# A change to a kernel

A Trainium2 kernel in raw Bass. Each change is traced through the code before it is run; then its result is given, and at the end why.

## The inputs

From the reference program:

~~~python
kernel_name = 'mk_flamingo_gated_d4_seqx_r4_c39a11'
~~~

The reference program's inputs, by name, type and shape:

~~~text
x: float32 [2, 1024, 256]
ctx_1024: float32 [2, 77, 256]
g_xattn: float32 [4]
g_ffn: float32 [4]
L0_ffn_w_gate: float32 [704, 256]
L0_ffn_w_up: float32 [704, 256]
L0_ffn_w_down: float32 [256, 704]
L1_xattn_Wq: float32 [256, 256]
L1_xattn_bq: float32 [256]
L1_xattn_Wk: float32 [256, 256]
L1_xattn_bk: float32 [256]
L1_xattn_Wv: float32 [256, 256]
L1_xattn_bv: float32 [256]
L1_xattn_We: float32 [256, 256]
L1_xattn_be: float32 [256]
L1_ffn_W1: float32 [256, 1024]
L1_ffn_b1: float32 [1024]
L1_ffn_W2: float32 [1024, 256]
L1_ffn_b2: float32 [256]
L2_xattn_ln_gamma: float32 [256]
L2_xattn_ln_beta: float32 [256]
L2_xattn_w_q: float32 [256, 1024]
L2_xattn_w_kv: float32 [256, 2048]
L2_xattn_w_out: float32 [1024, 256]
L2_xattn_b_out: float32 [256]
L2_xattn_gate: float32 [1]
L2_ffn_kernel: float32 [256, 256]
L2_ffn_bias: float32 [256]
L2_ffn_a: float32 [256, 16]
L2_ffn_b: float32 [16, 256]
L3_xattn_Wq: float32 [256, 256]
L3_xattn_bq: float32 [256]
L3_xattn_Wk: float32 [256, 256]
L3_xattn_bk: float32 [256]
L3_xattn_Wv: float32 [256, 256]
L3_xattn_bv: float32 [256]
L3_xattn_Wo: float32 [256, 256]
L3_xattn_bo: float32 [256]
L3_ffn_gate_w: float32 [16, 256]
L3_ffn_w_gate: float32 [16, 256, 128]
L3_ffn_w_up: float32 [16, 256, 128]
L3_ffn_w_down: float32 [16, 128, 256]
L3_ffn_sw_gate: float32 [256, 128]
L3_ffn_sw_up: float32 [256, 128]
L3_ffn_sw_down: float32 [128, 256]
~~~

## The kernel

This version passes the check below. Parts that the changes do not touch are left out, as marked.

~~~python
from contextlib import ExitStack
import concourse.bass as bass
from concourse import mybir
from concourse.alu_op_type import AluOpType as ALU
F32 = mybir.dt.float32
F32R = mybir.dt.float32r
BF16 = mybir.dt.bfloat16
I32 = mybir.dt.int32
ACT = mybir.ActivationFunctionType
AX_X = mybir.AxisListType.X
AX_XY = mybir.AxisListType.XY
RMAX = bass.bass_isa.ReduceOp.max
P = 128
D = 256
KD = D // P
B, S = 2, 1024
T = B * S // P
TB = T // B
SK = 77
H = 16
HK = H * SK
KT = -(-HK // P)
# ... lines 23 to 26 left out
FR = 88
NM1 = 1024 // P
NE = 16
EH = 128
G = 4
GT = T // G
MAGIC_INT = 1.5 * 2.0 ** 23
MAGIC_E2M1 = 1.5 * 2.0 ** 22
NUDGE = 1.0 - 2.0 ** -24
SCORE_BANKS = [(0, 6), (6, 12), (12, 16)]
PT_CHUNKS = [(0, 4), (4, 8), (8, 10)]
def tile_heads(t):
    return t * P // SK, min(H - 1, (t * P + P - 1) // SK)
class Count:
    def __init__(self, sem=None):
        self.sem, self.base, self.k, self.odd = sem, 0, 0, 0
    @property
    def n(self):
        return self.base + self.k
    def up(self):
        self.k += 1
        self.odd ^= 1
        return self.n
# ... lines 50 to 59 left out
def has(t):
    return not isinstance(t, int) or 0 <= t < T
def wait(eng, sem, value):
    if not (isinstance(value, int) and value <= 0):
        eng.wait_ge(sem, value)
def pipeline(eng, first, step, counts=(), last=T):
    for s in range(first, 4):
        step(s, s % 2)
    def pair(i):
        step(2 * i + 4, 0)
        step(2 * i + 5, 1)
    looped(eng, counts, (T - 6) // 2, pair)
    for s in range(T - 2, last + 1):
        step(s, s % 2)
def flamingo(nc, x_in, ctx_t, ctx_r, gates, tables, attn_in, bias_rows, fp4_in, ffn1_in, ffn2_in, moe_in,
             v_pairs, out):
    with ExitStack() as stack:
# ... lines 77 to 79 left out
        def sem(name):
            return enter(nc.semaphore(name))
        x = sb("x", [P, T * D])
        ident = sb("ident", [P, P])
        ones3 = sb("ones3", [96, P], BF16)
        sel = sb("sel", [96, NE, P], BF16)
        pmask = sb("pmask", [P, KT, 3])
# ... lines 87 to 92 left out
        brow = sb("brow", [96, 5 * D], BF16)
# ... lines 94 to 101 left out
        small = sb("small", [P, 64])
# ... lines 103 to 108 stand in the diff
        zone13, zone13_at = region("zone13", 10456)
        work, work_at = region("work", 8960)
        def carve(arena, at, shape, dt=F32, rows=P):
# ... lines 112 to 122 left out
            elif len(shape) == 3:
                ap = ap.rearrange("p (a b c) -> p a b c", a=shape[0], b=shape[1])
# ... lines 125 to 143 stand in the diff
        A[1] = carve(early, at, (KD, B * HK))
        wguT = carve(early, at, (KD, 2 * FI))
# ... lines 146 to 149 left out
        W1 = carve(early, at, (KD, 1024))
        W2 = carve(early, at, (NM1, D))
# ... lines 152 to 157 stand in the diff
        x_hi = rounded("x_hi", zone13_at, 0, [P, KD, T * P])
        x_lo = rounded("x_lo", zone13_at, KD * T * P, [P, KD, T * P])
        bank = [enter(nc.psum_tensor(f"bank{n}", [P, 512], F32)) for n in range(8)]
        ld = {n: sem(f"ld_{n}") for n in ("x", "const", "ctx", "gate", "bias", "a2", "a3", "a1", "fp4_gate", "fp4_up", "fp4_down", "gate_w", "w1",
# ... lines 162 to 165 left out
        def end_stage(eng, name):
            eng.drain().then_inc(stage_done, 1)
            nstage[name] = nstage.get(name, 0) + 1
            eng.wait_ge(stage_done, NENG * nstage[name])
# ... lines 170 to 176 stand in the diff
        def link(dve, instruction):
            instruction.then_inc(chain, 1)
            dve.wait_ge(chain, chain_n.up())
        def settle(eng, taken=vector_waits_taken):
            eng.sem_inc(taken, 1)
        def stage_sems(name, *names):
            return {n: sem(f"{name}_{n}") for n in names}
        FRONT = ("stat_ready", "rstd_ready", "xn_ready", "tr_filled", "tr_copied")
        set_s = stage_sems("setup", "dve_filled", "dve_read", "act_filled", "act_read", "hi_done", "kb_ready",
# ... lines 186 to 193 stand in the diff
               2: stage_sems("ffn2", *FRONT, "y_ready", "y_read"),
               3: stage_sems("moe", *FRONT, "gu_ready", "silu_done", "h_ready", "u_read", "y_ready", "y_read",
# ... lines 196 to 206 left out
        def ln_root(pool, t, slot, s):
            wait(pool, s["stat_ready"], t + 1)
            pool.tensor_tensor(rstd[:, slot:slot + 1], ve[:, slot:slot + 1], mhalf[:, 0:1],
                               ALU.pow).then_inc(s["rstd_ready"], 1)
# ... lines 211 to 214 left out
        def transposes(pe, s, tr, blocks, banks):
            wait(pe, s["tr_copied"], tr.n - 1)
            dst = bank[banks[tr.odd]]
            at = 0
            for src, rows in blocks:
                n = src.shape[0]
                last = pe.transpose(dst[0:rows, at:at + n], src, ident[0:n, 0:n])
                at += n
            last.then_inc(s["tr_filled"], 1)
            tr.up()
        def take(act, s, tr, dst, rows, cols, banks, shape=None):
            src = bank[banks[tr.odd]][0:rows, 0:cols]
            if shape:
                src = src.rearrange("p (a b) -> p a b", a=shape)
            act.wait_ge(s["tr_filled"], tr.up())
            act.copy(dst, src).then_inc(s["tr_copied"], 1)
        at = [0]
        xn = [carve(work, at, (D,)) for _ in range(2)]
        xnT = [carve(work, at, (KD, P)) for _ in range(2)]
        common = at[0]
# ... lines 235 to 241 stand in the diff
        hm = [carve(work, at, (FI,)) for _ in range(2)]
        hq = [carve(work, at, (FP,)) for _ in range(2)]
# ... lines 244 to 248 left out
        at = [2 * D]
# ... lines 250 to 255 left out
        at = [2 * D]
# ... lines 257 to 268 left out
        WIDTH = {1: 16, 2: 64, 3: 16}
        OUT_BANKS = {1: [(0, 16)], 2: SCORE_BANKS, 3: [(0, 16)]}
# ... lines 271 to 307 left out
        before, total = {}, 0
        for part, l in (("kv", 3), ("bias", 3), ("kv", 2), ("bias", 2), ("kv", 1), ("bias", 1)):
# ... lines 310 to 438 left out
        def setup_scalar(act, part, l):
# ... lines 440 to 451 left out
            if part == "A":
# ... lines 453 to 455 left out
                for m in range(KD):
                    a = by_batch(A[l][:, m, :])
                    for t in range(nt):
                        for c0, c1 in head_chunks(hpt):
                            n = c1 - c0
                            na += 1
                            src = by_batch(bank[4 + (na - 1) % 4][:, 0:n * B * SK])
# ... lines 463 to 467 left out
        def setup_pool(pool, l):
            b, e, nt, hpt = setup_buffers(l)
            pool.wait_ge(ld[f"vin{l}"], 16 * 4)
            vb = Vb[l].rearrange("p (b t s e) -> p b t s e", b=B, t=KT, s=3)
            for bb in range(B):
# ... lines 473 to 479 stand in the diff
            s = set_s
            sp.wait_ge(s["dve_read"], before["bias", l])
            for bb in range(B):
                sp.dma_start(v_pairs[l][bb * HK:(bb + 1) * HK, :].rearrange("(h k) e -> k h e", h=H),
                             b["v"][:, bb, :].rearrange("k (h e) -> k h e", h=H)).then_inc(ld[f"vout{l}"], 16)
# ... lines 485 to 500 left out
        def fp4_scale(dve, src, sc, inv, apply=True):
# ... lines 502 to 511 left out
        at = [0]
# ... lines 513 to 518 left out
        at = [0]
# ... lines 520 to 663 left out
        def gates_scalar(act):
            act.wait_ge(ld["gate"], 16)
            act.activation(tg[:], small[:, 16:25], ACT.Tanh).then_inc(q_s["tanh"], 1)
# ... lines 667 to 684 stand in the diff
            def step(t, p):
                if has(t):
                    pe.wait_ge(s["tr_copied"], tr.n)
                    wait(pe, s["exp_done"], t - 1)
# ... lines 689 to 720 left out
        def att0_vector(dve):
            s = a_s[0]
            def step(t, p):
# ... lines 724 to 731 left out
                if has(t - 1):
                    y = bank[6 + p]
                    dve.wait_ge(s["y_ready"], t)
                    link(dve, dve.reciprocal(small[:, 2:3], y[:, D:D + 1]))
                    link(dve, dve.tensor_tensor(small[:, 3:4], small[:, 2:3], tg[:, 0:1], ALU.mult))
                    dve.scalar_tensor_tensor(xt(t - 1), y[:, 0:D], small[:, 3:4], xt(t - 1), ALU.mult,
# ... lines 738 to 896 stand in the diff
        def ffn0_tensor(pe):
            s, tr = f_s[0], Count()
            def step(t, p):
                units = []
# ... lines 901 to 946 left out
        NH, NX = FI // QB, D // QB
# ... lines 948 to 1005 left out
        def group_transposes(pe, s, tr, t, j):
            pe.wait_ge(s["xn_ready"], t + 1)
            wait(pe, s["tr_copied"], tr.n)
            for k in range(KD):
                last = pe.transpose(bank[5][:, k * P:(k + 1) * P], xn[j % 2][:, k * P:(k + 1) * P], ident[:])
            last.then_inc(s["tr_filled"], 1)
            tr.up()
        def group_front_vector(dve, s, j, t0):
            if j < GT:
                ln_stats(dve, t0 + j, j, s)
# ... lines 1016 to 1033 stand in the diff
                for n, (w, a, k) in enumerate(passes):
# ... lines 1035 to 1041 stand in the diff
                w2 = slice(2048 + m * D, 2048 + (m + 1) * D)
# ... lines 1043 to 1048 left out
                if m == NM1 - 1:
                    for j in range(GT):
                        last = pe.matmul(bank[6 + j // 2][:, (j % 2) * D:(j % 2 + 1) * D], ones3[:],
                                         brow[:, D:2 * D], start=False, stop=True, skip_group_check=True)
                    last.then_inc(s["y_ready"], 1)
# ... lines 1054 to 1067 stand in the diff
            down(G - 1, NM1 - 1)
            end_stage(pe, "pe")
        def ffn1_scalar(act):
# ... lines 1071 to 1075 left out
            def unit(g, m):
                n = NM1 * g + m + 1
                wait(act, s["lo_done"], n - 2)
                act.wait_ge(s["h_ready"], n)
                act.activation(rf[m % 2], bank[m % 2][:], ACT.Relu, bias=b1c[:, m:m + 1]).then_inc(s["relu_done"], 1)
# ... lines 1081 to 1096 stand in the diff
            def side(g1, at, m):
                if m <= GT:
                    group_front_vector(dve, s, m, g1 * GT)
                if 2 <= m < GT + 2:
                    j = m - 2
                    cols = bass.ds(at + j * P, P)
# ... lines 1103 to 1111 left out
            def group(g, next_at, front, first=False):
                for m in range(NM1):
                    if front:
                        side(g + 1, next_at, m)
                    dve.wait_ge(s["hi_done"], NM1 * g + m + 1)
                    dve.tensor_tensor(r_lo[m % 2][:], rf[m % 2], r_hi[m % 2][:].bitcast(F32),
                                      ALU.subtract).then_inc(s["lo_done"], 1)
                    if m == 1 and not first:
                        residual(g - 1)
# ... lines 1121 to 1142 left out
        def ffn2_scalar(act):
            s, tr = f_s[2], Count()
            def step(t, p):
# ... lines 1146 to 1151 stand in the diff
            s = f_s[2]
            def step(t, p):
                if has(t + 1):
                    wait(dve, s["tr_filled"], t)
# ... lines 1156 to 1158 left out
                if has(t - 1):
                    dve.wait_ge(s["y_ready"], t)
                    dve.scalar_tensor_tensor(xt(t - 1), bank[7 - p][:, 0:D], tg[:, 6:7], xt(t - 1), ALU.mult,
                                             ALU.add).then_inc(s["y_read"], 1)
# ... lines 1163 to 1181 stand in the diff
                    passes = [(w, a, k) for w, a in ((gw_hi, x_hi), (gw_hi, x_lo), (gw_lo, x_hi)) for k in range(KD)]
# ... lines 1183 to 1195 left out
                if e == CT_AT:
                    pe.wait_ge(s["comb_ready"], g1 + 1)
                    pe.wait_ge(s["tr_copied"], tr.n)
                    for j in range(GT):
                        last = pe.transpose(bank[5][0:96, j * P:(j + 1) * P], comb[:, j, :], ident[:])
# ... lines 1201 to 1206 stand in the diff
                    passes = [(w, a, k) for w, a in ((ew_hi, x_hi), (ew_hi, x_lo), (ew_lo, x_hi)) for k in range(KD)]
# ... lines 1208 to 1215 left out
            def down(g, e):
                pe.wait_ge(s["h_ready"], NU * g + e + 1)
                if e == 0:
                    wait(pe, s["y_read"], GT * g)
                for j in range(GT):
                    for n, (h, w) in enumerate(((h_hi, ew_hi), (h_hi, ew_lo), (h_lo, ew_hi))):
                        last = pe.matmul(bank[6 + j // 2][:, (j % 2) * D:(j % 2 + 1) * D],
                                         h[slot(e)][:, j * P:(j + 1) * P], weights(w, e, 2),
                                         start=e == 0 and j % 2 == 0 and n == 0, stop=e == NE and n == 2,
                                         skip_group_check=True)
                if e == NE:
                    last.then_inc(s["y_ready"], 1)
# ... lines 1228 to 1252 left out
        def moe_scalar(act):
# ... lines 1254 to 1260 stand in the diff
                if e == LG_AT:
                    act.wait_ge(s["tr_filled"], tr.up())
                    act.copy(lgT, bank[5][0:NE, :]).then_inc(s["tr_copied"], 1)
# ... lines 1264 to 1273 left out
            def unit(g, e):
                n = NU * g + e + 1
                wait(act, s["h_done"], prev_unit(g, e))
                act.wait_ge(s["gu_ready"], n)
# ... lines 1278 to 1291 stand in the diff
        def moe_vector(dve):
            s = f_s[3]
            dve.memset(comb, 0.0)
            link(dve, dve.tensor_copy(gw_hi[:], gwT[:]))
# ... lines 1296 to 1302 stand in the diff
                                      x_hi[:, :, cols].bitcast(F32), ALU.subtract).then_inc(s["tr_copied"], 1)
# ... lines 1304 to 1315 left out
                if e == TOP_AT:
# ... lines 1317 to 1329 left out
                    for r in range(3):
                        last = dve.tensor_tensor(comb[:, :, 32 * r:32 * r + NE], rep,
# ... lines 1332 to 1363 left out
            def group(g, front, first=False):
                for e in range(NU):
                    unit(g, e, lambda: side(g + 1, e) if front else None)
                    if e == 1 and not first:
                        residual(g - 1)
# ... lines 1369 to 1375 left out
        def moe_pool_extra(pool):
            s = f_s[3]
            def extra(g):
                wait(pool, s["n2_ready"], g + 1)
                pool.tensor_tensor(small[:, 4:8], small[:, 0:4], mhalf[:], ALU.pow).then_inc(s["rn_ready"], 1)
            return extra
# ... lines 1382 to 1384 left out
        def _(sp):
# ... lines 1386 to 1409 left out
            for dst, src in ((k2, ffn2_in[0]), (la, ffn2_in[1]), (lb, ffn2_in[2])):
                sp.dma_start(dst, src).then_inc(ld["ffn2"], 16)
            sp.dma_start(wgr, moe_in[0]).then_inc(ld["gate_w"], 16)
            setup_sync(sp, 1)
            sp.dma_start(braw, bias_rows).then_inc(ld["bias"], 16)
# ... lines 1415 to 1424 stand in the diff
            sp.wait_ge(ld["x"], 32)
        @block.tensor
        def _(pe):
# ... lines 1428 to 1434 left out
            quantised_tensor(pe, "down")
# ... lines 1436 to 1490 left out
        def _(pool):
# ... lines 1492 to 1503 left out
# ... lines 1504 to 1516 stand in the diff
# ... lines 1517 to 1532 left out
    first = np.array([tile_heads(t)[0] for t in range(KT)])
    slot = pair // SK - first[:, None]
    pmask = ((slot[:, :, None] == np.arange(3)) & (pair[:, :, None] < HK)).transpose(1, 0, 2)
# ... lines 1536 to 1539 left out
    row = np.arange(P)
# ... lines 1541 to 1578 left out
    def experts_up(w, shared):
        every = np.concatenate([w, shared[None]])
        return every.reshape(NE + 1, KD, P, EH).transpose(2, 0, 1, 3).reshape(P, NE + 1, KD * EH)
    down = np.concatenate([i["L3_ffn_w_down"], i["L3_ffn_sw_down"][None]]).transpose(1, 0, 2)
    experts = np.concatenate([experts_up(i["L3_ffn_w_gate"], i["L3_ffn_sw_gate"]),
                              experts_up(i["L3_ffn_w_up"], i["L3_ffn_sw_up"]), down], axis=2)
    moe_in = [dram("gate_w_in", i["L3_ffn_gate_w"]), dram("experts_in", experts.reshape(P, -1))]
    x_in = dram("x_in", i["x"].reshape(B * S, D))
    v_pairs = {l: nc.dram_tensor(f"v_pairs{l}", (B * HK, e), F32, kind="Internal").ap()
# ... lines 1588 to 1593 left out
~~~

## The check

Each version is built for the chip and then run in the instruction-level simulator with its race detector on. The run must end, and the outputs must be finite and agree with the reference within bounds. A version can fail by a data race, a semaphore race, a deadlock, NaN or inf, wrong values, a read of memory that it has not written, or a refusal by the build. The simulator fills memory that was never written with NaN and refuses most reads of bytes that still belong to an earlier tile.

## Change 1, to the kernel above

~~~diff
--- before.py
+++ after.py
@@ -103,6 +103,7 @@
         def region(name, words):
             slab = sb(name, [P, words])
             return slab, nc.sbuf_base - 4 * words
+        LAST_SPLIT = 10
         EW = KD * EH * 2 + D
         early, early_at = region("early", 13376)
         zone2, zone2_at = region("zone2", (NE + 1) * EW)
@@ -125,19 +126,21 @@
             return ap
         def rounded(name, base, word, shape):
             return nc.alloc_sbuf_tensor_at(name, shape, F32R, offset=base + 4 * word)
+        VW = {1: 17, 2: 65, 3: 17}
         A, crow, Vb, Wo = {}, {}, {}, {}
         at = [0]
         A[2] = carve(zone2, at, (KD, B * HK))
         crow[2] = carve(zone2, at, (B * HK,), BF16, 96)
-        Vb[2] = carve(zone2, at, (B * KT * 3 * 65,))
+        wo_at = at[0]
         Wo[2] = carve(zone2, at, (8, D))
+        Vb[2] = carve(zone2, at, (B * KT * 3 * VW[2],))
         W2f = carve(zone2, at, (KD, D))
         zone2_used = at[0]
         at = [0]
         A[3] = carve(zone13, at, (KD, B * HK))
         for l in (1, 3):
             crow[l] = carve(zone13, at, (B * HK,), BF16, 96)
-            Vb[l] = carve(zone13, at, (B * KT * 3 * 17,))
+            Vb[l] = carve(zone13, at, (B * KT * 3 * VW[l],))
             Wo[l] = carve(zone13, at, (2, D))
         zone13_used = at[0]
         at = [0]
@@ -152,6 +155,28 @@
         w12_raw = early[:, FP4_END:FP4_END + 4096]
         w12_lo = rounded("w12_lo", early_at, FP4_END, [P, 4096])
         w12_hi = rounded("w12_hi", early_at, KD * B * HK, [P, 4096])
+        a2_raw = zone2[:, 0:KD * B * HK]
+        a2_lo = rounded("a2_lo", zone2_at, 0, [P, KD * B * HK])
+        a2_hi = rounded("a2_hi", early_at, 0, [P, KD * B * HK])
+        a3_raw = zone13[:, 0:KD * B * HK]
+        a3_lo = rounded("a3_lo", zone13_at, 0, [P, KD * B * HK])
+        a3_hi = rounded("a3_hi", zone2_at, 0, [P, KD * B * HK])
+        a1_raw = early[:, 0:KD * B * HK]
+        a1_lo = rounded("a1_lo", early_at, 0, [P, KD * B * HK])
+        A1_HI_AT = 5888
+        a1_hi = (rounded("a1_hi0", work_at, A1_HI_AT, [P, B * HK]),
+                 rounded("a1_hi1", early_at, KD * B * HK, [P, B * HK]))
+        A_PARTS = {1: ([(a1_hi[0], 0), (a1_hi[1], 0)], [(a1_lo, k * B * HK) for k in range(KD)]),
+                   2: tuple([(a, k * B * HK) for k in range(KD)] for a in (a2_hi, a2_lo)),
+                   3: tuple([(a, k * B * HK) for k in range(KD)] for a in (a3_hi, a3_lo))}
+        wo_raw = zone2[:, wo_at:wo_at + 8 * D]
+        wo_lo = rounded("wo_lo", zone2_at, wo_at, [P, 8 * D])
+        at = [KD * B * HK]
+        wo_hi = rounded("wo_hi", early_at, at[0], [P, 8 * D])
+        at[0] += 8 * D
+        onT_hi = rounded("onT_hi", early_at, at[0], [P, 8, P])
+        onT_lo = rounded("onT_lo", early_at, at[0] + 8 * P, [P, 8, P])
+        assert at[0] + 16 * P <= 13376
         ew_raw = early[:, 0:(NE + 1) * EW]
         ew_lo = rounded("ew_lo", early_at, 0, [P, (NE + 1) * EW])
         ew_hi = rounded("ew_hi", zone2_at, 0, [P, (NE + 1) * EW])
@@ -170,7 +195,11 @@
         vector_waits_taken = sem("vector_waits_taken")
         tensor_waits_taken = sem("tensor_waits_taken")
         pool_waits_taken = sem("pool_waits_taken")
-        w_hi_done = {1: sem("w12_hi_done"), 3: sem("experts_hi_done")}
+        w_hi_done = sem("w_hi_done")
+        w_lo_done = sem("w_lo_done")
+        HI_BEFORE = {"A1": 0, "W12": 4, "A2": 4 + 16, "Wo": 20 + T, "A3": 24 + T, "experts": 24 + 2 * T}
+        LO_BEFORE = {w: n - 2 for w, n in HI_BEFORE.items()}
+        a1_lo_by_vector = sem("a1_lo_by_vector")
         chain = sem("vector_chain")
         chain_n = Count(chain)
         pool_chain = sem("pool_chain")
@@ -186,8 +215,8 @@
                            "vp_zero", "vb_ready")
         q_s = stage_sems("fp4w", "m_ready", "pool_ready", "vector_ready", "misc", "amax", "gw",
                          "tanh", "bias_hi")
-        a_s = {l: stage_sems(f"att{l}", *FRONT, "s_ready", "s_read", "exp_done", "o_ready", "on_ready", "y_ready",
-                       "y_read") for l in range(4)}
+        a_s = {l: stage_sems(f"att{l}", *FRONT, "s_ready", "s_read", "exp_done", "y_ready", "y_read",
+                             *(("o_ready", "on_ready", "hi_done") if l else ())) for l in range(4)}
         f_s = {0: stage_sems("ffn0", *FRONT, "gu_ready", "silu_done", "h_done", "m_ready", "mx_ready", "hq_ready",
                        "y_ready", "y_read"),
                1: stage_sems("ffn1", *FRONT, "h_ready", "relu_done", "hi_done", "lo_done", "h_used", "x_hi_done", "y_ready", "y_read"),
@@ -235,7 +264,10 @@
         prob = [carve(work, at, (KT * P,)) for _ in range(2)]
         probT = carve(work, at, (KT, P))
         onorm = carve(work, at, (1024,))
-        onormT = carve(work, at, (8, P))
+        onormT = carve(work, [at[0] - 3 * D], (2, P))
+        assert at[0] <= A1_HI_AT and A1_HI_AT + B * HK <= 8960 - 2 * D
+        xT_hi = [rounded(f"xT_hi{k}", work_at, 2 * D + k * D, [P, KD, P]) for k in range(2)]
+        xT_lo = [rounded(f"xT_lo{k}", work_at, 8960 - 2 * D + k * D, [P, KD, P]) for k in range(2)]
         at = [common]
         sg = carve(work, at, (2, FI // 2))
         hy = [carve(work, at, (FI,)) for _ in range(2)]
@@ -473,7 +505,8 @@
                 for j in range(3):
                     pool.tensor_tensor(vb[:, bb, :, j, 0:e], b["vp"][:, bb * KT:(bb + 1) * KT, :],
                                        pmask[:, :, j:j + 1].to_broadcast([P, KT, e]), ALU.mult)
-                last = pool.tensor_tensor(vb[:, bb, :, :, e], pmask[:], pmask[:], ALU.mult)
+                for c in range(e, VW[l]):
+                    last = pool.tensor_tensor(vb[:, bb, :, :, c], pmask[:], pmask[:], ALU.mult)
             last.then_inc(set_s["vb_ready"], 1)
         def setup_sync(sp, l):
             b, e, nt, hpt = setup_buffers(l)
@@ -667,18 +700,34 @@
         def bias_scalar(act):
             act.wait_ge(ld["bias"], 16 * 2)
             act.copy(brow[:], braw).then_inc(q_s["bias_hi"], 1)
-        def weight_parts(l, n):
-            raw, hi, lo, width = {1: (w12_raw, w12_hi, w12_lo, 4096 // T), 3: (ew_raw, ew_hi, ew_lo, EW)}[l]
-            cols = bass.ds(n * width, width)
-            return raw[:, cols], hi[:, cols], lo[:, cols]
-        def split_scalar(act, l, n):
-            raw, hi, _ = weight_parts(l, n)
-            act.copy(hi, raw).then_inc(w_hi_done[l], 1)
-        def split_pool(pool, l, n):
-            raw, hi, lo = weight_parts(l, n)
-            wait(pool, w_hi_done[l], n + 1)
+        def expert_place(e):
+            return e + NE + 1 - LAST_SPLIT if not isinstance(e, int) or e < LAST_SPLIT else e - LAST_SPLIT
+        def weight_parts(w, n):
+            if w == "A1":
+                at, c = n % 2 * B * HK + n // 2 * HK, n // 2 * HK
+                return a1_raw[:, at:at + HK], a1_hi[n % 2][:, c:c + HK], a1_lo[:, at:at + HK]
+            if w == "W12" and n % 2 == 0:
+                return tuple(a[:, 0:2048].rearrange("p (a b) -> p a b", a=KD)[:, :, n // 2 * P:(n // 2 + 1) * P]
+                             for a in (w12_raw, w12_hi, w12_lo))
+            if w == "W12":
+                at, width = 2048 + n // 2 * D, D
+            elif w == "experts":
+                at, width = expert_place(n) * EW, EW
+            else:
+                width = 8 * D // 4 if w == "Wo" else KD * B * HK // T
+                at = n * width
+            return tuple(a[:, bass.ds(at, width)] for a in
+                         {"W12": (w12_raw, w12_hi, w12_lo), "A2": (a2_raw, a2_hi, a2_lo),
+                          "A3": (a3_raw, a3_hi, a3_lo), "Wo": (wo_raw, wo_hi, wo_lo),
+                          "experts": (ew_raw, ew_hi, ew_lo)}[w])
+        def split_scalar(act, w, n):
+            raw, hi, _ = weight_parts(w, n)
+            act.copy(hi, raw).then_inc(w_hi_done, 1)
+        def split_pool(pool, w, n):
+            raw, hi, lo = weight_parts(w, n)
+            pool.wait_ge(w_hi_done, HI_BEFORE[w] + n + 1)
             settle(pool, pool_waits_taken)
-            pool.tensor_tensor(lo, raw, hi.bitcast(F32), ALU.subtract)
+            pool.tensor_tensor(lo, raw, hi.bitcast(F32), ALU.subtract).then_inc(w_lo_done, 1)
         TR34 = (3, 4)
         def att0_tensor(pe):
             s, tr = a_s[0], Count()
@@ -738,159 +787,196 @@
                                              ALU.add).then_inc(s["y_read"], 1)
             pipeline(dve, -2, step, [(chain_n, 8)])
             end_stage(dve, "dve")
-        def roots_pool(pool, s):
-            l = {a_s[n]["rstd_ready"]: n for n in (1, 3)}.get(s["rstd_ready"])
-            split = l is not None
-            for t in range(2 if split else 0):
-                ln_root(pool, t, t, s)
-            with pool.Fori(1 if split else 0, T // 2) as i:
+        def roots_pool(pool, s, behind=None, start=0, pieces=0, between=()):
+            first = 2 if between else start // 2 + 1 if behind else 0
+            for t in range(2 * first):
+                ln_root(pool, t, t % 2, s)
+                for w, n in between[t - 1:t] if t else ():
+                    split_pool(pool, w, n)
+            for w, n in between[2 * first - 1:] if between else ():
+                split_pool(pool, w, n)
+            with pool.Fori(first, T // 2) as i:
                 for p in range(2):
                     ln_root(pool, 2 * i + p, p, s)
-                if split:
+                if behind:
                     for p in range(2):
-                        split_pool(pool, l, 2 * i + p - 2)
-            for n in range(T - 2, {1: T, 3: NE + 1}[l]) if split else ():
-                split_pool(pool, l, n)
+                        split_pool(pool, behind, 2 * i + p - start - 2)
+            for n in range(T - start - 2, pieces) if behind else ():
+                split_pool(pool, behind, n)
             end_stage(pool, "pool")
+        def three(a, b):
+            return (a[0], b[0]), (a[0], b[1]), (a[1], b[0])
+        def value_items(l):
+            return [(g, k, max(tile_heads(k)[0], h0), min(tile_heads(k)[1], h1 - 1))
+                    for g, (h0, h1) in enumerate(OUT_BANKS[l]) for k in range(KT)
+                    if max(tile_heads(k)[0], h0) <= min(tile_heads(k)[1], h1 - 1)]
         def att_tensor(pe, l):
             s, tr = a_s[l], Count()
-            e = WIDTH[l]
-            nt = H * e // P
-            ob = OUT_BANKS[l]
-            no = len(ob)
-            ot_units = max(1, nt // 4)
-            v_cols = KT * 3 * (e + 1)
-            row = {1: 0, 2: 2, 3: 4}[l]
+            no, nt, vw = len(OUT_BANKS[l]), H * WIDTH[l] // P, VW[l]
+            on_units, row = max(1, nt // 4), {1: 0, 2: 2, 3: 4}[l]
+            def scores(t, p, j):
+                h0, h1 = SCORE_BANKS[j]
+                wait(pe, s["s_read"], 3 * t - 2 + j)
+                n, col = (h1 - h0) * SK, (t // TB) * HK + h0 * SK
+                dst = bank[j][:, 0:n]
+                for i, (x_, a) in enumerate(three((xT_hi[p], xT_lo[p]), A_PARTS[l])):
+                    for k in range(KD):
+                        pe.matmul(dst, x_[:, k, :], a[k][0][:, bass.ds(col + a[k][1], n)],
+                                  start=i == 0 and k == 0, stop=False)
+                pe.matmul(dst, ones3[:], crow[l][:, bass.ds(col, n)], start=False, stop=True).then_inc(s["s_ready"], 1)
+            def project(t, unit):
+                pe.wait_ge(s["tr_copied"], unit)
+                wait(pe, s["y_read"], t - 2)
+                for k in range(nt):
+                    for i, (o, w) in enumerate(three((onT_hi, onT_lo), (wo_hi, wo_lo)) if l == 2 else ((onormT, Wo[l]),)):
+                        pe.matmul(bank[7][:, 0:D], o[:, k, :], w[:, k * D:(k + 1) * D] if l == 2 else w[:, k, :],
+                                  start=k == 0 and i == 0, stop=False)
+                pe.matmul(bank[7][:, 0:D], ones3[:], brow[:, row * D:(row + 1) * D], start=False,
+                          stop=True).then_inc(s["y_ready"], 1)
+            def values(t, p, units):
+                v0 = ((t - 1) // TB) * KT * 3 * vw
+                chunks = 0
+                for g, k, a, z in value_items(l):
+                    mine = [w[1] for w in value_items(l) if w[0] == g]
+                    h0, a0 = OUT_BANKS[l][g][0], tile_heads(k)[0]
+                    if k == mine[0]:
+                        wait(pe, s["on_ready"], no * (t - 1) + g - 1)
+                    if k // 4 == chunks:
+                        pe.wait_ge(s["tr_copied"], units[chunks])
+                        chunks += 1
+                    dst = bank[5 + (g + 1 - p) % 2][:, (a - h0) * vw:(z + 1 - h0) * vw]
+                    last = pe.matmul(dst, probT[:, k, :],
+                                     Vb[l][:, bass.ds(v0 + (k * 3 + a - a0) * vw, (z - a + 1) * vw)],
+                                     start=k == mine[0], stop=k == mine[-1], skip_group_check=True)
+                    if k == mine[-1]:
+                        last.then_inc(s["o_ready"], 1)
             def step(t, p):
+                if l == 1 and isinstance(t, int) and t in (0, 3):
+                    pe.wait_ge(*((a1_lo_by_vector, 2) if t == 0 else (w_lo_done, 2)))
                 if has(t):
                     pe.wait_ge(s["tr_copied"], tr.n)
-                    for j, (h0, h1) in enumerate(SCORE_BANKS):
-                        wait(pe, s["s_read"], 3 * t - 2 + j)
-                        n, col = (h1 - h0) * SK, (t // TB) * HK + h0 * SK
-                        dst = bank[j][:, 0:n]
-                        for k in range(KD):
-                            pe.matmul(dst, xnT[p][:, k, :], A[l][:, k, bass.ds(col, n)], start=k == 0, stop=False)
-                        pe.matmul(dst, ones3[:], crow[l][:, bass.ds(col, n)], start=False,
-                                  stop=True).then_inc(s["s_ready"], 1)
+                    scores(t, p, 0)
                 if has(t - 2):
-                    for u in range(ot_units):
+                    for u in range(on_units):
                         n = min(4, nt)
                         pe.wait_ge(s["on_ready"], no * (t - 2) + (1 if no == 1 else 2 + u))
-                        transposes(pe, s, tr, [(onorm[:, k * P:(k + 1) * P], P) for k in range(n * u, n * u + n)],
+                        transposes(pe, s, tr, [(onorm[:, k * P:(k + 1) * P], P) for k in range(n * u, n * u + n)], TR34)
+                    on_unit = tr.n
+                units = []
+                for j in range(3):
+                    if has(t) and j < 2:
+                        scores(t, p, j + 1)
+                    if has(t - 1):
+                        if j == 0:
+                            pe.wait_ge(s["exp_done"], t)
+                        transposes(pe, s, tr, [(prob[1 - p][:, k * P:(k + 1) * P], P) for k in range(*PT_CHUNKS[j])],
                                    TR34)
-                    ot_unit = tr.n
-                units = []
-                if has(t - 1):
-                    pe.wait_ge(s["exp_done"], t)
-                    for c0, c1 in PT_CHUNKS:
-                        transposes(pe, s, tr, [(prob[1 - p][:, k * P:(k + 1) * P], P) for k in range(c0, c1)], TR34)
                         units.append(tr.n)
-                        if len(units) == 2:
-                            if has(t - 2):
-                                project(t, ot_unit)
-                            values(t, 0, units, p)
-                elif has(t - 2):
-                    project(t, ot_unit)
                 if has(t + 1):
                     pe.wait_ge(s["xn_ready"], t + 2)
                     transposes(pe, s, tr, [(xn[1 - p][:, k * P:(k + 1) * P], P) for k in range(KD)], TR34)
+                if l == 2 and isinstance(t, int) and t == 2:
+                    pe.wait_ge(w_lo_done, LO_BEFORE["Wo"] + 4)
+                if has(t - 2):
+                    project(t, on_unit)
                 if has(t - 1):
-                    values(t, 1, units, p)
-            def project(t, ot_unit):
-                pe.wait_ge(s["tr_copied"], ot_unit)
-                wait(pe, s["y_read"], t - 2)
-                for k in range(nt):
-                    pe.matmul(bank[7][:, 0:D], onormT[:, k, :], Wo[l][:, k, :], start=k == 0, stop=False)
-                pe.matmul(bank[7][:, 0:D], ones3[:], brow[:, row * D:(row + 1) * D], start=False,
-                          stop=True).then_inc(s["y_ready"], 1)
-            def values(t, part, units, p):
-                v0 = ((t - 1) // TB) * v_cols
-                work_list = []
-                for g, (h0, h1) in enumerate(ob):
-                    for k in range(KT):
-                        a, z = tile_heads(k)
-                        a2, z2 = max(a, h0), min(z, h1 - 1)
-                        if a2 <= z2:
-                            work_list.append((g, k, a2, z2, a))
-                first_half = [w for w in work_list if w[1] < 4 and (no == 1 or w[0] == 0)]
-                items = first_half if part == 0 else [w for w in work_list if w not in first_half]
-                for g, k, a, z, a0 in items:
-                    mine = [w for w in work_list if w[0] == g]
-                    h0 = ob[g][0]
-                    if mine[0][1] == k:
-                        wait(pe, s["on_ready"], no * (t - 1) + g - 1)
-                    unit = [n for n, (c0, c1) in enumerate(PT_CHUNKS) if c0 <= k < c1][0]
-                    pe.wait_ge(s["tr_copied"], units[unit])
-                    odd = (g + (1 - p)) % 2
-                    dst = bank[5 + odd][:, (a - h0) * (e + 1):(z + 1 - h0) * (e + 1)]
-                    last = pe.matmul(dst, probT[:, k, :],
-                                     Vb[l][:, bass.ds(v0 + (k * 3 + a - a0) * (e + 1), (z - a + 1) * (e + 1))],
-                                     start=mine[0][1] == k, stop=mine[-1][1] == k, skip_group_check=True)
-                    if mine[-1][1] == k:
-                        last.then_inc(s["o_ready"], 1)
-            pipeline(pe, -1, step, [(tr, 2 * (4 + ot_units))], T + 1)
+                    values(t, p, units)
+            pipeline(pe, -1, step, [(tr, 2 * (4 + on_units))], T + 1)
             end_stage(pe, "pe")
         def att_scalar(act, l):
             s, tr = a_s[l], Count()
-            nt = H * WIDTH[l] // P
-            ot_units = max(1, nt // 4)
+            on_units = max(1, H * WIDTH[l] // P // 4)
+            def take_high(dst, n):
+                src = bank[TR34[tr.odd]][:, 0:n * P].rearrange("p (a b) -> p a b", a=n)
+                act.wait_ge(s["tr_filled"], tr.up())
+                act.copy(dst, src).then_inc(s["hi_done"], 1)
             def step(t, p):
-                if has(t - 2):
-                    for u in range(ot_units):
-                        n = min(4, nt)
-                        take(act, s, tr, onormT[:, n * u:n * u + n, :], P, n * P, TR34, n)
+                if l == 1 and isinstance(t, int) and t == -1:
+                    for n in range(2):
+                        split_scalar(act, "A1", n)
+                if has(t - 2) and l == 2:
+                    for u in range(on_units):
+                        take_high(onT_hi[:, 4 * u:4 * u + 4, :], 4)
+                elif has(t - 2):
+                    take(act, s, tr, onormT, P, 2 * P, TR34, 2)
                 if has(t - 1):
+                    if has(t - 2) and l == 2:
+                        act.wait_ge(s["tr_copied"], tr.n)
                     for c0, c1 in PT_CHUNKS:
                         take(act, s, tr, probT[:, c0:c1, :], P, (c1 - c0) * P, TR34, c1 - c0)
                 if has(t + 1):
-                    take(act, s, tr, xnT[1 - p], P, D, TR34, KD)
+                    take_high(xT_hi[1 - p][:], KD)
+                if isinstance(t, int) and t == -1:
+                    for w, n in {1: [("A1", 2), ("A1", 3)], 2: [("Wo", n) for n in range(4)], 3: []}[l]:
+                        split_scalar(act, w, n)
                 if has(t):
                     act.wait_ge(s["s_read"], 3 * t + 3)
                     act.activation(prob[p][:, 0:HK], prob[p][:, 0:HK], ACT.Exp).then_inc(s["exp_done"], 1)
-                    if l in w_hi_done:
-                        split_scalar(act, l, t)
-            if l in w_hi_done:
-                act.wait_ge(*{1: (ld["w1"], 32), 3: (ld["moe"], 16)}[l])
-            pipeline(act, -1, step, [(tr, 2 * (4 + ot_units))], T + 1)
+                if l == 3 and (not isinstance(t, int) or 4 <= t < 14):
+                    split_scalar(act, "experts", t - 4)
             if l == 3:
-                split_scalar(act, l, NE)
+                act.wait_ge(ld["moe"], 16)
+            pipeline(act, -1, step, [(tr, 2 * (4 + on_units))], T + 1)
             end_stage(act, "act")
         def att_vector(dve, l):
-            s = a_s[l]
-            e = WIDTH[l]
-            ob = OUT_BANKS[l]
-            no = len(ob)
+            s, tr, his = a_s[l], Count(), Count()
+            e, no, vw = WIDTH[l], len(OUT_BANKS[l]), VW[l]
+            on_units = max(1, H * e // P // 4)
             gate = {1: tg[:, 1:2], 2: tg2[:], 3: tg[:, 3:4]}[l]
-            mx = small[:, 32:48]
-            rs = small[:, 48:64]
+            mx, rs = small[:, 32:48], small[:, 48:64]
+            def take_low(dst, hi, n):
+                src = bank[TR34[tr.odd]][:, 0:n * P].rearrange("p (a b) -> p a b", a=n)
+                tr.up()
+                dve.wait_ge(s["hi_done"], his.up())
+                dve.tensor_tensor(dst, src, hi.bitcast(F32), ALU.subtract).then_inc(s["tr_copied"], 1)
             def step(t, p):
+                def shift(j):
+                    h0, h1 = SCORE_BANKS[j]
+                    n = h1 - h0
+                    sc = bank[j][:, 0:n * SK].rearrange("p (h k) -> p h k", h=n)
+                    dve.wait_ge(s["s_ready"], 3 * t + j + 1)
+                    link(dve, dve.tensor_reduce(mx[:, h0:h1], sc, AX_X, ALU.max))
+                    dve.tensor_tensor(prob[p][:, h0 * SK:h1 * SK].rearrange("p (h k) -> p h k", h=n), sc,
+                                      mx[:, h0:h1, None].to_broadcast([P, n, SK]),
+                                      ALU.subtract).then_inc(s["s_read"], 1)
                 if has(t):
-                    for j, (h0, h1) in enumerate(SCORE_BANKS):
-                        n = h1 - h0
-                        sc = bank[j][:, 0:n * SK].rearrange("p (h k) -> p h k", h=n)
-                        dve.wait_ge(s["s_ready"], 3 * t + j + 1)
-                        link(dve, dve.tensor_reduce(mx[:, h0:h1], sc, AX_X, ALU.max))
-                        dve.tensor_tensor(prob[p][:, h0 * SK:h1 * SK].rearrange("p (h k) -> p h k", h=n), sc,
-                                          mx[:, h0:h1, None].to_broadcast([P, n, SK]),
-                                          ALU.subtract).then_inc(s["s_read"], 1)
+                    shift(0)
+                if has(t - 2) and l != 2:
+                    tr.up()
+                elif has(t - 2):
+                    for u in range(on_units):
+                        take_low(onT_lo[:, 4 * u:4 * u + 4, :], onT_hi[:, 4 * u:4 * u + 4, :], 4)
+                for j in range(3 if has(t - 1) else 0):
+                    tr.up()
+                if has(t):
+                    shift(1)
                 if has(t + 1):
                     ln_apply(dve, t + 1, 1 - p, s, xn[1 - p]).then_inc(s["xn_ready"], 1)
+                if has(t):
+                    shift(2)
                 if has(t + 2):
                     ln_stats(dve, t + 2, p, s, twice=l == 2)
+                if l == 1 and isinstance(t, int) and t == -1:
+                    for n in range(2):
+                        raw, hi, lo = weight_parts("A1", n)
+                        dve.wait_ge(w_hi_done, n + 1)
+                        dve.tensor_tensor(lo, raw, hi.bitcast(F32), ALU.subtract).then_inc(a1_lo_by_vector, 1)
+                if has(t + 1):
+                    take_low(xT_lo[1 - p][:], xT_hi[1 - p][:], KD)
                 if has(t - 2):
                     dve.wait_ge(s["y_ready"], t - 1)
                     dve.scalar_tensor_tensor(xt(t - 2), bank[7][:, 0:D], gate, xt(t - 2), ALU.mult,
                                              ALU.add).then_inc(s["y_read"], 1)
                 if has(t - 1):
-                    for g, (h0, h1) in enumerate(ob):
+                    for g, (h0, h1) in enumerate(OUT_BANKS[l]):
                         n = h1 - h0
-                        o = bank[5 + (g + 1 - p) % 2][:, 0:n * (e + 1)].rearrange("p (h e) -> p h e", h=n)
+                        o = bank[5 + (g + 1 - p) % 2][:, 0:n * vw].rearrange("p (h e) -> p h e", h=n)
                         dve.wait_ge(s["o_ready"], no * (t - 1) + g + 1)
                         link(dve, dve.reciprocal(rs[:, h0:h1], o[:, :, e]))
                         dve.tensor_tensor(onorm[:, h0 * e:h1 * e].rearrange("p (h e) -> p h e", h=n), o[:, :, 0:e],
                                           rs[:, h0:h1, None].to_broadcast([P, n, e]),
                                           ALU.mult).then_inc(s["on_ready"], 1)
-            pipeline(dve, -2, step, [(chain_n, 2 * (3 + 2 + no))], T + 1)
+            pipeline(dve, -2, step, [(tr, 2 * (4 + on_units)), (his, 6 if l == 2 else 2), (chain_n, 2 * (3 + 2 + no))], T + 1)
             end_stage(dve, "dve")
         HALF = FI // 2
         TR45 = (4, 5)
@@ -1016,18 +1102,29 @@
             if j > 0:
                 t = t0 + j - 1
                 ln_apply(dve, t, j - 1, s, xn[(j - 1) % 2]).then_inc(s["xn_ready"], 1)
-        def roots_groups(pool, s, extra=None):
-            with pool.Fori(0, G) as g:
+        def roots_groups(pool, s, extra=None, pieces=(), start=0):
+            for t in range(2 * GT):
+                ln_root(pool, t, t % GT, s)
+                for w, n in pieces[2 * (t - start):2 * (t - start) + 2] if t >= start else ():
+                    split_pool(pool, w, n)
+                if extra and t % GT == GT - 1:
+                    extra(t // GT)
+            with pool.Fori(2, G) as g:
                 for j in range(GT):
                     ln_root(pool, g * GT + j, j, s)
                 if extra:
                     extra(g)
+            if not extra:
+                for n in range(T):
+                    split_pool(pool, "A2", n)
             end_stage(pool, "pool")
         def ffn1_tensor(pe):
             s, tr = f_s[1], Count()
             for j in range(GT):
                 group_transposes(pe, s, tr, j, j)
-            def up(g, at, m):
+            def up(g, at, m, first=False):
+                if first:
+                    pe.wait_ge(w_lo_done, LO_BEFORE["W12"] + 2 * m + 1)
                 wait(pe, s["relu_done"], NM1 * g + m - 1)
                 passes = [(w, a, k) for w, a in ((w12_hi, xg_hi), (w12_hi, xg_lo), (w12_lo, xg_hi))
                           for k in range(KD)]
@@ -1035,7 +1132,9 @@
                     last = pe.matmul(bank[m % 2][:], w[:, k * 1024 + m * P:k * 1024 + (m + 1) * P],
                                      a[:, k, bass.ds(at, 512)], start=n == 0, stop=n == len(passes) - 1)
                 last.then_inc(s["h_ready"], 1)
-            def down(g, m):
+            def down(g, m, first=False):
+                if first:
+                    pe.wait_ge(w_lo_done, LO_BEFORE["W12"] + 2 * m + 2)
                 pe.wait_ge(s["lo_done"], NM1 * g + m + 1)
                 if m == 0:
                     wait(pe, s["y_read"], GT * g)
@@ -1054,14 +1153,15 @@
             def group(g, at, front, first=False):
                 pe.wait_ge(s["tr_copied"], tr.n)
                 for m in range(NM1):
-                    up(g, at, m)
+                    up(g, at, m, first)
                     if m >= 2:
-                        down(g, m - 2)
+                        down(g, m - 2, first)
                     elif not first:
                         down(g - 1, NM1 - 2 + m)
                     if front and 0 < m <= GT:
                         group_transposes(pe, s, tr, g * GT + GT + m - 1, m - 1)
             group(0, 0, True, True)
+            pe.wait_ge(w_lo_done, LO_BEFORE["W12"] + 2 * NM1)
             looped(pe, [(tr, GT)], G - 2, lambda i: group(i + 1, i * -512 + 512, True))
             group(G - 1, (G - 1) % 2 * 512, False)
             down(G - 1, NM1 - 2)
@@ -1081,16 +1181,23 @@
                 wait(act, s["h_used"], n - 2)
                 act.wait_ge(s["relu_done"], n)
                 act.copy(r_hi[m % 2][:], rf[m % 2]).then_inc(s["hi_done"], 1)
-            def group(g, next_at, front):
+            def group(g, next_at, front, pieces=()):
                 for m in range(NM1):
                     unit(g, m)
                     if front and 0 < m <= GT:
                         take_tile(next_at, m - 1)
+                    for n in pieces[m:m + 1]:
+                        split_scalar(act, "A2", n)
+            act.wait_ge(ld["w1"], 32)
+            for n in range(NM1):
+                split_scalar(act, "W12", n)
             for j in range(GT):
                 take_tile(0, j)
-            group(0, 512, True)
+            for n in range(NM1, 2 * NM1):
+                split_scalar(act, "W12", n)
+            group(0, 512, True, range(NM1))
             looped(act, [(tr, GT)], G - 2, lambda i: group(i + 1, i * 512, True))
-            group(G - 1, None, False)
+            group(G - 1, None, False, range(NM1, 2 * NM1))
             end_stage(act, "act")
         def ffn1_vector(dve):
             s = f_s[1]
@@ -1146,6 +1253,8 @@
                 if has(t + 1):
                     wait(act, s["y_ready"], t)
                     take(act, s, tr, xnT[1 - p], P, D, TR34, KD)
+                if has(t):
+                    split_scalar(act, "A3", t)
             pipeline(act, -1, step, [(tr, 2)])
             end_stage(act, "act")
         def ffn2_vector(dve):
@@ -1163,19 +1272,19 @@
             pipeline(dve, -2, step, [(chain_n, 4)])
             end_stage(dve, "dve")
         NU = NE + 1
-        XT_AT, LG_AT, BT_AT, Z_AT, SIG_AT, TOP_AT, CT_AT, SPLIT_AT = range(1, 5), 6, 8, 9, 9, 10, 12, 13
+        XT_AT, LG_AT, BT_AT, Z_AT, SIG_AT, TOP_AT, CT_AT, SPLIT_AT = range(2, 6), 7, 9, 10, 10, 11, 13, 14
         def prev_unit(g, e):
             return NU * g + e + 1 - (1 if e == 0 else 3 if e == 1 else 2)
         def slot(e):
             return 2 if e == NE else e % 2
         def weights(part, e, which, k=0):
-            at = e * EW + which * KD * EH
+            at = expert_place(e) * EW + which * KD * EH
             return part[:, at:at + D] if which == 2 else part[:, at + k * EH:at + (k + 1) * EH]
         def moe_tensor(pe):
             s, tr = f_s[3], Count()
             def side(g1, e):
                 if e in XT_AT:
-                    group_transposes(pe, s, tr, g1 * GT + e - 1, e - 1)
+                    group_transposes(pe, s, tr, g1 * GT + e - 2, e - 2)
                 if e == LG_AT:
                     pe.wait_ge(s["tr_copied"], tr.n)
                     cols = bass.ds(g1 * 512, 512)
@@ -1201,6 +1310,8 @@
                     last.then_inc(s["tr_filled"], 1)
                     tr.up()
             def gate_up(g, e):
+                if isinstance(g, int) and g == 0 and e >= LAST_SPLIT:
+                    pe.wait_ge(w_lo_done, LO_BEFORE["experts"] + e + 1)
                 cols = bass.ds(g * 512, 512)
                 for which, freed in ((0, "silu_done"), (1, "u_read")):
                     wait(pe, s[freed], prev_unit(g, e))
@@ -1254,7 +1365,7 @@
             s, tr = f_s[3], Count()
             def side(g1, e):
                 if e in XT_AT:
-                    t = g1 * GT + e - 1
+                    t = g1 * GT + e - 2
                     act.wait_ge(s["tr_filled"], tr.up())
                     act.copy(x_hi[:, :, bass.ds(t * P, P)], bank[5][:, 0:D].rearrange("p (a b) -> p a b", a=KD)
                              ).then_inc(s["x_hi_done"], 1)
@@ -1278,14 +1389,16 @@
                 act.activation(esg[e % 2], bank[e % 2][:], ACT.Silu).then_inc(s["silu_done"], 1)
                 act.wait_ge(s["h_done"], n)
                 act.copy(h_hi[slot(e)][:], hf[e % 2]).then_inc(s["hi_done"], 1)
-            def group(g, front):
+            def group(g, front, first=False):
                 for e in range(NU):
                     unit(g, e)
                     if front:
                         side(g + 1, e)
+                    if first and e < NU - LAST_SPLIT:
+                        split_scalar(act, "experts", LAST_SPLIT + e)
             for e in range(NU):
                 side(0, e)
-            group(0, True)
+            group(0, True, True)
             looped(act, [(tr, 7)], G - 2, lambda i: group(i + 1, True))
             group(G - 1, False)
             end_stage(act, "act")
@@ -1296,7 +1409,7 @@
             dve.tensor_tensor(gw_lo[:], gwT[:], gw_hi[:].bitcast(F32), ALU.subtract).then_inc(s["gw_ready"], 1)
             def side(g1, e):
                 if e - 1 in XT_AT:
-                    t = g1 * GT + e - 2
+                    t = g1 * GT + e - 3
                     cols = bass.ds(t * P, P)
                     dve.wait_ge(s["x_hi_done"], t + 1)
                     dve.tensor_tensor(x_lo[:, :, cols], bank[5][:, 0:D].rearrange("p (a b) -> p a b", a=KD),
@@ -1415,10 +1528,10 @@
             end_stage(sp, "sp")
             sp.dma_start(W1, ffn1_in[0]).then_inc(ld["w1"], 16)
             sp.dma_start(W2, ffn1_in[1]).then_inc(ld["w1"], 16)
-            for _ in range(4):
+            for _ in range(5):
                 end_stage(sp, "sp")
             sp.dma_start(ew_raw, moe_in[1]).then_inc(ld["moe"], 16)
-            for _ in range(4):
+            for _ in range(3):
                 end_stage(sp, "sp")
             sp.dma_start(out.rearrange("(t p) d -> p t d", p=P),
                          x[:].rearrange("p (t d) -> p t d", t=T)).then_inc(ld["x"], 16)
@@ -1504,13 +1617,14 @@
             roots_pool(pool, a_s[0])
             ffn0_pool(pool)
             zero_pads(pool)
-            roots_pool(pool, a_s[1])
-            roots_groups(pool, f_s[1])
+            roots_pool(pool, a_s[1], between=[("A1", 2), ("A1", 3)])
+            roots_groups(pool, f_s[1], pieces=[("W12", n) for n in range(2 * NM1)])
             zero_pads(pool)
-            roots_pool(pool, a_s[2])
-            roots_pool(pool, f_s[2])
-            roots_pool(pool, a_s[3])
-            roots_groups(pool, f_s[3], moe_pool_extra(pool))
+            roots_pool(pool, a_s[2], between=[("Wo", n) for n in range(4)])
+            roots_pool(pool, f_s[2], "A3", 0, T)
+            roots_pool(pool, a_s[3], "experts", 4, LAST_SPLIT)
+            roots_groups(pool, f_s[3], moe_pool_extra(pool),
+                         [("experts", n) for n in range(LAST_SPLIT, NE + 1)], GT)
 def kernel(**inputs):
     import numpy as np
     import concourse.bacc as bacc
~~~

### Trace

1. Hunks in the diff's order.
- LAST_SPLIT = 10.
- VW table (17/65/17). Wo[2] moves ahead of Vb[2], and wo_at is recorded.
- New fp32r views: a2/a3/a1 hi and lo, wo hi and lo, onT hi and lo.
- One w_hi_done and one w_lo_done, with HI_BEFORE/LO_BEFORE; a1_lo_by_vector; att sems gain hi_done.
- onormT shrinks into the tail of onorm; xT_hi/xT_lo are placed in work.
- Vb ones-columns loop.
- expert_place, weight_parts, split_scalar, split_pool.
- roots_pool, att_tensor, att_scalar, att_vector rewritten (banks 0-7).
- roots_groups, ffn1 tensor and scalar: W12 and A2 splits.
- ffn2_scalar: A3 splits.
- MoE: side units shift by one, weights() uses expert_place, new wait in gate_up, scalar splits in group 0.
- SP: the expert DMA moves one stage later.
- Pool call list.

2. Counts, with T=16. HI_BEFORE is A1 0, W12 4, A2 20, Wo 36, A3 40, experts 56. Scalar issues 4, 16, 16, 4, 16, 17 copies in that order, so the bases match. The vector engine subtracts A1 pieces 0 and 1 and counts them on a1_lo_by_vector, hence the -2 in LO_BEFORE. These close.

3. Places. KD\*B\*HK = 4928 words. a2_hi is early 0..4928, wo_hi 4928..6976, onT_hi to 8000, onT_lo to 9024, under the asserted 13376. In work, xn, xnT, prob, probT and onorm give 512+512+2560+1280+1024 = 5888, equal to A1_HI_AT; a1_hi[0] ends at 8352 and xT_lo starts at 8448. onormT takes words 5120..5376, inside onorm's 4864..5888; layers 1 and 3 use only 256 words of onorm, to 5120. Closed.

4. Could the expert DMA land on a2_hi or wo_hi? `ew_raw` is early 0..13056. SP now passes five end_stage calls after W1 instead of four, and 5+3 equals the old 4+4. The fifth is att2, the last reader of early. Closed.

5. Attention, tr_copied with two incrementers. In layer 2 scalar copies onT_hi, vector's `take_low` increments tr_copied, and scalar does `act.wait_ge(s["tr_copied"], tr.n)` before the probT copies. The xT unit's low part is counted by vector, and PE waits `tr_copied >= tr.n` at the next step before new transposes. The increments stay ordered.

6. Attention progress at a middle trip. PE: scores 0, onorm transposes, scores 1, the first prob transposes, scores 2, the other prob transposes, xn transposes, project, values. Vector: shift 0, low parts of onT, shift 1, ln_apply, shift 2, stats, low part of xT, residual, normalise. The prob transposes need the onT low parts, which follow only shift 0. The xn transposes need ln_apply, which follows shift 1. project for t-2 precedes values, and vector reads y before o. No cycle.

7. Pool `between` in att2: first=2. Roots 0..3 are interleaved with Wo pieces 0,1,2, then piece 3. Root 3 needs stats 3, given by vector at t=1; PE's wait for 34+4 is at t=2. Closed. In att1, A1 piece 3 follows root 2, whose stats come at t=0; PE waits at t=3. Closed.

8. ffn1: pool does root t, then W12 pieces 2t and 2t+1. PE up(0,4) needs piece 8, behind root 4, whose stats come from vector's side at m=0. up(0,7) needs piece 14, behind root 7, stats at m=3. Down m waits for piece 2m+1. Scalar never waits on these lows. Closed.

9. A3 in ffn2: a3_hi is zone2 0..4928, A2's old place, past att2. W2f lies past that range. roots_pool(…, "A3", 0, T): first=1, Fori gives n=0..13, the tail gives 14 and 15. Closed.

10. Experts in att3. Scalar splits n=t-4 for t=4..13, so 0..9. Pool has first=3, and n=2i+p-6 for i=3..7 gives 0..9. The hi destination is `expert_place(n) * EW` with EW=768: place 7..16, words 5376..13056 of zone2. This stays clear of a3_hi, 0..4928, still read by PE. In MoE group 0 scalar splits 10..16 to places 0..6, pool takes them after roots 4..7, and gate_up for e>=10 waits. The last piece precedes extra(1). Order and space close.

11. What data lies at those places? weight_parts returns `tuple(a[:, bass.ds(at, width)] ...)` for raw, hi and lo alike, so the raw read is also at expert_place(n)\*EW. The hi and lo for unit 0 are made from ew_raw block 7. weights() reads the same place for unit 0, so unit 0 computes with whatever the DMA left in block 7.

12. Who fills block 7? `sp.dma_start(ew_raw, moe_in[1])` copies straight. On the host, experts_up does `every = np.concatenate([w, shared[None]])`, down is concatenated the same way, and `dram("experts_in", experts.reshape(P, -1))` has no roll or reordering. Block 7 is therefore expert 7. The diff has no hunk on those host lines and none that changes the DMA to two ranges.

13. Might the routing compensate? gate_w_in is the plain L3_ffn_gate_w, and vector writes comb at `32 * r:32 * r + NE` in expert order; no hunk alters comb, sel or the use of e. So unit e is weighted by the gate of expert e but applies expert (e+7) mod 17: unit 0 uses expert 7, unit 9 uses expert 16 (the shared one), unit 10 uses expert 0. Unit 16, the shared path, uses expert 6. Every token gets a wrong MoE output.

14. Are these values finite, and is every byte written? All 17 blocks come from the DMA, and the map is a permutation of 0..16, so no NaN and no unwritten read. The error reaches x through the layer-3 tanh gate; its size depends on drawn gates that are not printed, but unrelated expert weights change the whole term.

15. Remaining MoE shift: XT_AT 2..5 with t=g1\*GT+e-2 on PE and scalar; vector tests e-1 in XT_AT with t=g1\*GT+e-3. The indices agree. LG_AT 7 follows vector's last low part at e=6. Closed.

16. Weighing: synchronisation and layout close wherever lines are printed. The certain fault on every schedule is the expert order: places are rotated by 7 on chip while the host array and its single DMA keep natural order. The forecast is a run that ends with finite but wrong outputs.

Verdict before the run: it gives wrong values (chance of passing: 5 in 100).

### Result

The version deadlocked.

~~~text
DeadlockException: Deadlock detected!
simulate(): machine quiescent with 11 timeline(s) still parked — deadlock:
  Core 0: ACT waits for DVE, DVE waits for PL, PL waits for ACT.
  The program has branches, so an instruction said to be still to come may never run.
  Core 0: ACT is stuck at I-7461 (TensorCopy, kernel.py:1391): moe_h_done (Sem241) is 5 and must be >= 6. DVE I-10526 (TensorTensor, kernel.py:1464) would add 1, but comes 4 instructions after I-10519, where DVE is stuck; 45 more instructions would add to it.
  Core 0: DVE is stuck at I-10519 (TensorScalarPtr, kernel.py:242): moe_rstd_ready (Sem230) is 7 and must be >= 8. PL I-11821 (TensorTensor, kernel.py:238) would add 1, but comes 2 instructions after I-11818, where PL is stuck; 4 more instructions would add to it.
  Core 0: PL is stuck at I-11818 (EventSemaphore, just before kernel.py:730): w_hi_done (Sem126) is 71 and must be >= 72. ACT I-7464 (TensorCopy, kernel.py:725) would add 1, but comes 2 instructions after I-7461, where ACT is 
~~~

## Trying a fix

ACT needs moe_h_done 6 in unit 5; DVE needs moe_rstd_ready 8, root 7, before adding it. PL holds w_hi_done 71 of 72, 56 + 16: expert piece 15. The cut ACT line places its copy two instructions later, after unit 5. The slice `pieces[2 * (t - start):2 * (t - start) + 2]` puts pieces 14 and 15 between roots 6 and 7, closing the cycle. The repair must put at most pieces 10 to 14 before root 7. A lag of one does so; W12 keeps its order. Steps 11 to 13 found a separate fault: rotated places over unrotated data. A host roll by 7 mends it and keeps one DMA and its count of 16; LAST_SPLIT becomes global for it.

~~~diff
--- before.py
+++ after.py
@@ -29,4 +29,5 @@
 NE = 16
 EH = 128
+LAST_SPLIT = 10
 G = 4
 GT = T // G
@@ -104,5 +105,4 @@
             slab = sb(name, [P, words])
             return slab, nc.sbuf_base - 4 * words
-        LAST_SPLIT = 10
         EW = KD * EH * 2 + D
         early, early_at = region("early", 13376)
@@ -1106,5 +1106,6 @@
             for t in range(2 * GT):
                 ln_root(pool, t, t % GT, s)
-                for w, n in pieces[2 * (t - start):2 * (t - start) + 2] if t >= start else ():
+                at = 2 * (t - start) - (1 if extra else 0)
+                for w, n in pieces[max(0, at):at + 2] if t >= start else ():
                     split_pool(pool, w, n)
                 if extra and t % GT == GT - 1:
@@ -1697,4 +1698,5 @@
     experts = np.concatenate([experts_up(i["L3_ffn_w_gate"], i["L3_ffn_sw_gate"]),
                               experts_up(i["L3_ffn_w_up"], i["L3_ffn_sw_up"]), down], axis=2)
+    experts = np.roll(experts, NE + 1 - LAST_SPLIT, axis=1)
     moe_in = [dram("gate_w_in", i["L3_ffn_gate_w"]), dram("experts_in", experts.reshape(P, -1))]
     x_in = dram("x_in", i["x"].reshape(B * S, D))
~~~

Pool now takes piece 10 after root 4, 11 and 12 after root 5, 13 and 14 after root 6, and 15 and 16 after root 7. ACT had already copied piece 14 in the failed run, so root 7 can complete. All seven pieces remain. The roll puts expert e at expert_place(e). The remaining risk is extra(1), still behind piece 16, whose users are left out but likely run later, and any race past the old stop. Chance of passing: 85 in 100.

The patched version passed the check.

The run confirms that the two repairs together pass; neither was run alone, and the patched version was not run on a chip. The patch cures the cycle and keeps every piece, giving up only the place of pieces 11, 13 and 15 one root earlier. All seven could also follow root 7. That users of `extra(1)` "likely run later" was a guess at left-out lines.

## Why change 1 failed

The deciding rule comes from the code: each engine passes its waits in order, so a wait placed in front of a root must not need anything that the root feeds. Before the change Pool's MoE groups held only roots and `extra`, with no wait for Scalar's copies.

A chip would be harmed too, since no completion can satisfy the three waits. The Trainium skill's page on debugging hangs lists an unsatisfiable set of semaphore waits as a cause. No chip run is shown.

The second rule: where `weights()` reads a block at a new place, the data must be laid out in that order as well.

The trace in hindsight. Step 10 went wrong. It wrote "pool takes them after roots 4..7" and "Order and space close", checking who consumes the low parts but not what Scalar must pass before making the high parts Pool waits for. Step 16 repeated the error: it wrote that synchronisation closes wherever lines are printed, and it forecast a run that ends.

The printed code shows a cycle without the message. At e = 5 Scalar runs `side(g + 1, e)` before `split_scalar(act, "experts", LAST_SPLIT + e)`. That side waits for the transposes of tile 4 + 5 - 2 = 7, which wait for `xn_ready` >= 8 and so for root 7. Pool holds root 7 behind piece 15. The run stopped slightly earlier, at `h_done`.

Step 8's reason, "Scalar never waits on these lows", is too weak. W12 closes because pieces 0 to 7 are copied before `take_tile` and pieces 8 to 15 after only tiles 0 to 3, while Pool reaches piece 8 behind root 4.

The expert order of steps 11 to 13 is a second fault in the printed code. The patched version removes it with `np.roll(experts, NE + 1 - LAST_SPLIT, axis=1)`. The deadlock came first, so its wrong values never showed in a run.

To carry over. When waits for another engine's pieces are inserted between instructions that feed a pipeline, compute for each piece what its producer must pass first, and check that none of it depends on an instruction queued behind that wait.
